# A change to a kernel

A Trainium2 kernel in Tile for eight cores. Each change is traced through the code before it is run; then its result is given, and at the end why.

## The inputs

From the reference program:

~~~python
kernel_name = 'mk_macaron_d1_jaxref_r8_150ebf'
_drawn_inputs = setup_float32
def setup_float32(seed: int=0):
    np.random.seed(seed)
    _w = jnp.asarray
    def _L0_attn_setup():
        import jax, jax.numpy as jnp
        import numpy as np
        B, S, E = (2, 512, 128)
        H = 16
        W = 32
        def _chunk3(x):
            prev = jnp.pad(x[:, :-1], ((0, 0), (1, 0), (0, 0), (0, 0), (0, 0)))
            nxt = jnp.pad(x[:, 1:], ((0, 0), (0, 1), (0, 0), (0, 0), (0, 0)))
            return jnp.stack([prev, x, nxt], axis=-1)
        key = jax.random.key(0)
        ks = jax.random.split(key, 4)
        hs = jax.random.normal(ks[0], (B, S, E), jnp.float32)
        def lin(k):
            kw, kb = jax.random.split(k)
            return (jax.random.normal(kw, (E, E), jnp.float32) * 0.02, jax.random.normal(kb, (E,), jnp.float32) * 0.02)
        Wq, bq = lin(ks[1])
        Wk, bk = lin(ks[2])
        Wv, bv = lin(ks[3])
        return {'hidden_states': hs, 'Wq': Wq, 'bq': bq, 'Wk': Wk, 'bk': bk, 'Wv': Wv, 'bv': bv}
    _L0_attn_in = _L0_attn_setup()
    def _L0_ffn_setup():
        import jax, jax.numpy as jnp
        import numpy as np
        D_MODEL = 128
        N_EXPERTS = 8
        TOP_K = 2
        HIDDEN = 4 * D_MODEL
        key = jax.random.key(0)
        ks = jax.random.split(key, 6)
        B, S = (2, 256)
        x = jax.random.normal(ks[0], (B, S, D_MODEL), dtype=jnp.float32)
        shared_w1 = jax.random.normal(ks[1], (HIDDEN, D_MODEL), dtype=jnp.float32) * 0.02
        shared_w2 = jax.random.normal(ks[2], (D_MODEL, HIDDEN), dtype=jnp.float32) * 0.02
        experts_w1 = jax.random.normal(ks[3], (N_EXPERTS, HIDDEN, D_MODEL), dtype=jnp.float32) * 0.02
        experts_w2 = jax.random.normal(ks[4], (N_EXPERTS, D_MODEL, HIDDEN), dtype=jnp.float32) * 0.02
        gate_w = jax.random.normal(ks[5], (N_EXPERTS, D_MODEL), dtype=jnp.float32) * 0.02
        return {'x': x, 'shared_w1': shared_w1, 'shared_w2': shared_w2, 'experts_w1': experts_w1, 'experts_w2': experts_w2, 'gate_w': gate_w}
    _L0_ffn_in = _L0_ffn_setup()
    _d = {'L0_attn_hidden_states': _L0_attn_in['hidden_states'], 'L0_attn_Wq': _L0_attn_in['Wq'], 'L0_attn_bq': _L0_attn_in['bq'], 'L0_attn_Wk': _L0_attn_in['Wk'], 'L0_attn_bk': _L0_attn_in['bk'], 'L0_attn_Wv': _L0_attn_in['Wv'], 'L0_attn_bv': _L0_attn_in['bv'], 'L0_ffn_shared_w1': _L0_ffn_in['shared_w1'], 'L0_ffn_shared_w2': _L0_ffn_in['shared_w2'], 'L0_ffn_experts_w1': _L0_ffn_in['experts_w1'], 'L0_ffn_experts_w2': _L0_ffn_in['experts_w2'], 'L0_ffn_gate_w': _L0_ffn_in['gate_w']}
    _x0 = _d['L0_attn_hidden_states']
    _d['L0_attn_hidden_states'] = jax.random.normal(jax.random.fold_in(jax.random.key(0), 1), (2, 1024, 128), dtype=_x0.dtype)
    del _x0
    return _d
def setup_float32(seed=0):
    import zlib
    import numpy as np
    out = dict(_drawn_inputs(seed))
    spreads = {}
    factors = {'L0_attn_Wq': 8.0,
     'L0_attn_bq': 26.34,
     'L0_attn_Wk': 8.0,
     'L0_attn_bk': 64.0,
     'L0_attn_bv': 2.703}
    for name, (base, spread) in spreads.items():
        noise = np.random.default_rng([zlib.crc32(name.encode()), seed]).standard_normal(out[name].shape)
        drawn = base * np.exp(spread * noise) if base else spread * noise
        out[name] = jnp.asarray(drawn.astype(out[name].dtype))
    for name, factor in factors.items():
        out[name] = (out[name] * factor).astype(out[name].dtype)
    return out
def setup_inputs():
    return {k: jnp.asarray(v).astype(jnp.bfloat16) for k, v in setup_float32(0).items()}
~~~

## The kernel

This version passes the check below.

~~~python
import numpy as np
import ml_dtypes
from concourse import bass, mybir
BF = mybir.dt.bfloat16
F32 = mybir.dt.float32
ALU = mybir.AluOpType
ACTF = mybir.ActivationFunctionType
AX = mybir.AxisListType
ENG = mybir.EngineType
NEG = -1.0e30
EPS = 1e-5
SCALE = float(1.0 / np.sqrt(8.0))
CH = {"A": [2, 3, 4, 5], "B": [0, 1, 6, 7]}
def input_shard_spec():
    return {"L0_attn_hidden_states": ("core_a", ("core_b", "hbm"), None)}
def _tables():
    bf = ml_dtypes.bfloat16
    c = np.zeros((128, 400), np.float32)
    c[:, :128] = np.eye(128)
    for q in range(128):
        if q % 32 < 4:
            c[q, 128 + q % 32] = -1.0
        for h in range(4):
            c[q, 144 + h * 32 + q % 32] = 1.0
        h = (q // 8) % 4
        c[q, 272 + 32 * h : 304 + 32 * h] = 1.0
    r = np.zeros((8, 128, 448), np.float32)
    for p in range(8):
        beg, end = p % 4 == 0, p % 4 == 3
        m = np.zeros((2, 32, 96), np.float32)
        for i in range(32):
            if beg:
                m[0, i, : 32 - i] = NEG
            if end:
                m[1, i, 95 - i :] = NEG
        for g in range(4):
            r[p, 32 * g : 32 * g + 32, :96] = m[0]
            r[p, 32 * g : 32 * g + 32, 96:192] = m[1]
        fl = np.ones(192, np.float32)
        if beg:
            fl[:32] = 0
        if end:
            fl[160:] = 0
        r[p, 0, 192:384] = fl - 1.0
        r[p, :, 384:416] = fl[0]
        r[p, :, 416:448] = fl[191]
    return c.astype(bf), r.astype(bf)
def kernel(tc, ins, outs):
    nc = tc.nc
    x = ins["L0_attn_hidden_states"][:, :, :].rearrange("b s d -> (b s) d")
    outr = outs[0][:, :, :].rearrange("b s d -> (b s) d").rearrange("(r q p t) d -> q p r (t d)", r=8, q=4, t=2)
    cnp, rnp = _tables()
    c_dram = nc.inline_tensor(cnp, name="c_tab")
    r_dram = nc.inline_tensor(rnp, name="r_tab")
    V, S, T, G = nc.vector, nc.scalar, nc.tensor, nc.gpsimd
    with (
        tc.sbuf_pool(name="const", bufs=1) as const,
        tc.sbuf_pool(name="work", bufs=3) as work,
        tc.psum_pool(name="psf", bufs=5) as psf,
        tc.psum_pool(name="psm", bufs=3) as psm,
        tc.manual_schedule(engines={ENG.PE, ENG.Activation, ENG.SP, ENG.DVE, ENG.Pool}),
    ):
        def bank(name, dt=F32, pool=None):
            pool = pool or psm
            return pool.tile([128, 512] if dt == F32 else [128, 1024], dt, name=name, tag="ps" + pool.name)
        def ct(shape, dt, name):
            return const.tile(shape, dt, name=name)
        xt = {k: ct([128, 128], BF, f"x{k}") for k in "BA"}
        nc.sync.dma_start(
            out=xt["B"][:], in_=x.rearrange("(q p) d -> q p d", q=4)[0:4:3, :, :]
        )
        nc.sync.dma_start(out=xt["A"][:], in_=x[64:192, :])
        sw = ct([128, 2, 512], BF, "sw")
        nc.scalar.dma_start(out=sw[:, 0, :], in_=ins["L0_ffn_shared_w1"][:, :].rearrange("(p j) d -> p (j d)", j=4))
        nc.scalar.dma_start(out=sw[:, 1, :], in_=ins["L0_ffn_shared_w2"][:, :])
        ident = ct([128, 128], BF, "ident")
        G.dma_start(out=ident[:], in_=c_dram[:, 0:128])
        gw = ct([8, 128], BF, "gw")
        G.dma_start(out=gw[:], in_=ins["L0_ffn_gate_w"][:, :])
        ew1, ew2 = ins["L0_ffn_experts_w1"], ins["L0_ffn_experts_w2"]
        swT = ct([128, 2, 512], BF, "swT")
        w1T = [[swT[:, 0, j * 128 : j * 128 + 128] for j in range(4)]]
        w2T = [[swT[:, 1, j * 128 : j * 128 + 128] for j in range(4)]]
        for a in range(0, 8, 2):
            t1 = ct([128, 1, 1024], BF, f"w1T{a}")
            t2 = ct([128, 4, 256], BF, f"w2T{a}")
            nc.sync.dma_start_transpose(out=t1[:], in_=ew1[a : a + 2, :, :].rearrange("e h d -> (e h) d"))
            nc.sync.dma_start_transpose(out=t2[:], in_=ew2[a : a + 2, :, :].rearrange("e d h -> (e d) h"))
            for i in range(2):
                w1T.append([t1[:, 0, i * 512 + j * 128 : i * 512 + j * 128 + 128] for j in range(4)])
                w2T.append([t2[:, j, i * 128 : i * 128 + 128] for j in range(4)])
        zero = ct([128, 512], BF, "zero")
        V.memset(zero[:], 0.0)
        mhalf = ct([128, 1], F32, "mhalf")
        G.memset(mhalf[:], -0.5)
        epst = ct([128, 1], F32, "epst")
        V.memset(epst[:], EPS)
        one = ct([128, 128], BF, "one")
        brow = ct([128, 3, 128], BF, "brow")
        G.memset(brow[:], 0.0)
        V.memset(one[:], 1.0)
        warm = ct([128, 1], F32, "warm")
        S.activation(warm[:], zero[:, 0:1], ACTF.Silu)
        def keep_busy(n, w=512):
            pw = bank("pw", pool=psf)
            for _ in range(n):
                T.matmul(pw[:, :w], lhsT=zero[:, :128], rhs=zero[:, :w], start=True, stop=True)
        def busy_with(p, n, lo=144):
            for _ in range(n):
                T.matmul(p[:, lo:512], lhsT=zero[:, :128], rhs=zero[:, lo:512], start=True, stop=True)
        keep_busy(6)
        class Ln:
            def __init__(self, xin):
                self.x = xin
                self.st = work.tile([128, 6], F32, name="st")
                self.mv = work.tile([128, 2], F32, name="mv")
                self.rs = work.tile([128, 1], F32, name="rs")
            def stats(self):
                V.bn_stats(self.st[:], self.x)
            def aggr(self):
                V.bn_aggr(self.mv[:], self.st[:])
            def rstd(self):
                V.tensor_scalar_add(self.rs[:], self.mv[:, 1:2], EPS)
                G.tensor_tensor(self.rs[:], self.rs[:], mhalf[:], ALU.pow)
            def std(self):
                S.activation(self.rs[:], self.mv[:, 1:2], ACTF.Sqrt, bias=epst[:])
            def recip(self):
                V.reciprocal(self.rs[:], self.rs[:])
            def norm(self):
                self.xn = work.tile([128, 128], BF, name="xn")
                V.tensor_scalar(self.xn[:], self.x, self.mv[:, 0:1], self.rs[:, 0:1], ALU.subtract, ALU.mult)
            def flip(self):
                pt = bank("pt", BF)
                T.transpose(pt[:, :128], self.xn[:], ident[:])
                return pt[:, :128]
        gwT = ct([128, 8], BF, "gwT")
        def gates(xs, name):
            R = []
            for k, xnT in xs:
                p = bank("plg")
                T.matmul(p[:, :8], lhsT=xnT, rhs=gwT[:], start=True, stop=True)
                l = work.tile([128, 8], F32, name="l")
                V.tensor_copy(l[:], p[:, :8])
                R.append([k, l])
            for r in R:
                v = work.tile([128, 8], F32, name="v")
                V.max(v[:], r[1][:])
                r.append(v)
            for r in R:
                d = work.tile([128, 1], F32, name="d")
                V.tensor_sub(d[:], r[2][:, 0:1], r[2][:, 1:2])
                r.append(d)
            return R, name
        def gates_tanh(st):
            for r in st[0]:
                th = work.tile([128, 1], F32, name="th")
                S.activation(th[:], r[3][:], ACTF.Tanh, scale=0.5)
                r[3] = th
        def gates_end(st):
            R, name = st
            for r in R:
                k, l, v, th = r
                h2 = work.tile([128, 1], F32, name="h2")
                V.tensor_scalar(h2[:], th[:], -0.25, 0.25, ALU.mult, ALU.add)
                a = work.tile([128, 8], F32, name="a")
                V.tensor_scalar(a[:], l[:], v[:, 0:1], th[:, 0:1], ALU.is_ge, ALU.mult)
                r += [h2, a]
            for k, l, v, th, h2, a in R:
                V.tensor_scalar(a[:], a[:], 0.5, h2[:, 0:1], ALU.mult, ALU.add)
            out = {}
            for k, l, v, th, h2, a in R:
                g = ct([128, 8], F32, f"{name}{k}")
                V.scalar_tensor_tensor(g[:], l[:], v[:, 1:2], a[:], ALU.is_ge, ALU.mult)
                out[k] = g
            return out
        class Ffn:
            def __init__(self, lead=2):
                self.q, self.lead = [], lead
            def push(self, e, xnT, acc_in, acc_out, g):
                hp = bank("hp", pool=psf)
                for j in range(4):
                    T.matmul(hp[:, j * 128 : (j + 1) * 128], lhsT=w1T[e][j], rhs=xnT, start=True, stop=True)
                s = work.tile([128, 512], BF, name="s", bufs=4)
                S.activation(s[:], hp[:], ACTF.Silu)
                self.q.append((e, s, acc_in, acc_out, g))
                if len(self.q) > self.lead:
                    self.pop()
            def pop(self):
                e, s, acc_in, acc_out, g = self.q.pop(0)
                eo = bank("eo", pool=psf)
                for j in range(4):
                    T.matmul(eo[:, :128], lhsT=s[:, j * 128 : (j + 1) * 128], rhs=w2T[e][j], start=j == 0, stop=j == 3)
                sc = 0.5 if e == 0 else g()[:, e - 1 : e]
                V.scalar_tensor_tensor(acc_out, eo[:, :128], sc, acc_in, ALU.mult, ALU.add)
        xnT = {k: ct([128, 128], BF, f"xnT{k}") for k in "BA"}
        acc1 = {k: ct([128, 128], F32, f"acc1{k}") for k in "BA"}
        lnB, lnA = Ln(xt["B"][:]), Ln(xt["A"][:])
        lnB.stats()
        lnB.aggr()
        lnB.rstd()
        lnA.stats()
        lnA.aggr()
        lnB.norm()
        lnA.rstd()
        def prep_shared(m):
            p = bank("psw", BF, pool=psf)
            for j in range(4):
                src = sw[:, 0, j * 128 : (j + 1) * 128] if m == 0 else sw[:, 1, :].rearrange("p (a j) -> p j a", j=4)[:, j, :]
                T.transpose(p[:, j * 128 : (j + 1) * 128], src, ident[:])
            S.copy(swT[:, m, :], p[:, :512])
        prep_shared(0)
        ptB = lnB.flip()
        V.tensor_copy(xnT["B"][:], ptB)
        prep_shared(1)
        wn = ct([128, 3, 128], BF, "wn")
        for i, n in enumerate("qkv"):
            G.dma_start(out=wn[:, i, :], in_=ins[f"L0_attn_W{n}"][:, :])
        for i, n in enumerate("qkv"):
            G.dma_start(out=brow[0:1, i, :], in_=ins[f"L0_attn_b{n}"][:].rearrange("(o p) -> o p", o=1))
        pid = nc.gpsimd.partition_id()
        cst = ct([128, 272], BF, "cst")
        G.dma_start(out=cst[:], in_=c_dram[:, 128:400])
        sel = cst[:, 0:4]
        hot = cst[:, 16:144]
        hmask = cst[:, 144:272].rearrange("p (o h q) -> p o h q", o=1, h=4)
        rk = ct([128, 448], BF, "rk")
        G.dma_start(out=rk[:], in_=r_dram[bass.ds(pid, 1), :, :].rearrange("a p c -> (a p) c"))
        absent = rk[:, 192:384]
        vaug = {k: ct([96, 4, 16, 9], BF, f"vaug{k}") for k in "AB"}
        mx = {k: ct([128, 4, 32], BF, f"mx{k}") for k in "AB"}
        for k in "AB":
            G.memset(vaug[k][:], 1.0)
            G.memset(mx[k][:], 0.0)
        wT = ct([128, 3, 128], BF, "wT")
        bcv = ct([128, 130], F32, "bcv")
        bc, bvb = bcv[:, 0:2], bcv[:, 2:130]
        f1 = Ffn()
        gt = {}
        gst = None
        for e in range(9):
            for k in "BA":
                if e == 0 and k == "A":
                    lnA.norm()
                    ptA = lnA.flip()
                    V.tensor_copy(xnT["A"][:], ptA)
                    p = bank("pg", BF)
                    T.transpose(p[:, :8], gw[:], ident[:8, :8])
                    V.tensor_copy(gwT[:], p[:, :8])
                f1.push(e, xnT[k][:], xt[k][:] if e == 0 else acc1[k][:], acc1[k][:], (lambda k=k: gt[k]))
                if e == 0 and k == "A":
                    gst = gates([(q, xnT[q][:]) for q in "BA"], "g1")
                    gates_tanh(gst)
                if e == 1 and k == "A":
                    gt = gates_end(gst)
            if e == 3:
                p = bank("pwq", BF)
                for i in range(3):
                    T.transpose(p[:, i * 128 : (i + 1) * 128], wn[:, i, :], ident[:])
                V.tensor_copy(wT[:], p[:, :384].rearrange("p (i c) -> p i c", i=3))
        x2T = ct([128, 256], BF, "x2T")
        x2E = ct([128, 192], BF, "x2E")
        hb = ct([128, 2, 32], BF, "hb")
        ev = ct([128, 8, 64], BF, "ev")
        with tc.collective(replica_groups=[list(range(8))], shared_outs=[ev[:]], sems=1) as cc:
            (recv,) = cc.sems
            lnB, lnA = Ln(acc1["B"][:]), Ln(acc1["A"][:])
            f1.pop()
            lnB.stats()
            f1.pop()
            lnB.aggr()
            lnB.std()
            lnA.stats()
            lnA.aggr()
            lnA.std()
            S.activation(warm[:], zero[:, 0:1], ACTF.Exp)
            p = bank("pbc")
            for i in range(2):
                T.matmul(p[:, i : i + 1], lhsT=brow[:, i, :], rhs=one[:, 0:1], start=True, stop=True)
            T.matmul(p[:, 2:130], lhsT=one[:], rhs=brow[:, 2, :], start=True, stop=True)
            lnB.recip()
            lnA.recip()
            lnB.norm()
            lnA.norm()
            keep_busy(4)
            ptB = lnB.flip()
            V.tensor_copy(x2E[:, 32:160], ptB)
            ptA = lnA.flip()
            V.tensor_copy(x2T[:, 64:192], ptA)
            V.tensor_copy(hb[:], x2E[:, 32:160].rearrange("p (a t) -> p a t", a=4)[:, 0:4:3, :])
            S.copy(bcv[:], p[:, 0:130])
            pqA = bank("pq")
            T.matmul(pqA[:, :128], lhsT=brow[:, 0, :], rhs=one[:], start=True, stop=False)
            cc.remote_dma_broadcast_einops(
                ev[:], hb[:].rearrange("p a t -> p (a t)"), remote_sem=recv, repeat="R p f -> S p R f"
            )
            G.tensor_copy(x2T[:, 0:64], x2E[:, 32:96])
            G.tensor_copy(x2T[:, 192:256], x2E[:, 96:160])
            cc.wait_inc(recv, 16, acquire=[ev[:]])
        kT = ct([128, 256], BF, "kT")
        kE = ct([128, 192], BF, "kE")
        qbd = {k: ct([128, 4, 4, 32], BF, f"qbd{k}") for k in "AB"}
        qs = ct([128, 4, 1, 32], BF, "qs")
        def project_q(k):
            p = pqA if k == "A" else bank("pq")
            rhs = x2T[:, 64:192] if k == "A" else x2E[:, 32:160]
            T.matmul(p[:, :128], lhsT=wT[:, 0, :], rhs=rhs, start=k == "B", stop=True)
            q = p[:, :128].rearrange("p (c o q) -> p c o q", c=4, o=1)
            if k == "B":
                S.activation(qs[:], q, ACTF.Identity, bias=bcv[:, 0:1])
                q = qs[:]
            return q
        def mask_q(k, q):
            (V if k == "A" else G).tensor_tensor(
                qbd[k][:], q.to_broadcast([128, 4, 4, 32]), hmask.to_broadcast([128, 4, 4, 32]), ALU.mult
            )
        def win(c, t, tE):
            if c == 0:
                return tE[:, 0:96]
            if c == 7:
                return tE[:, 96:192]
            return t[:, 32 * (c - 1) : 32 * (c - 1) + 96]
        def project_v(k, p):
            for i, c in enumerate(CH[k]):
                edge = {0: 0, 7: 1}.get(c)
                o = p[:96, i * 128 : (i + 1) * 128]
                T.matmul(o, lhsT=win(c, x2T, x2E), rhs=wT[:, 2, :], start=k == "A" or i == 0, stop=k == "A")
                if edge is not None:
                    T.matmul(
                        o, lhsT=absent[:, edge * 96 : edge * 96 + 96], rhs=brow[:, 2, :], start=False, stop=i == 3
                    )
            return p
        def copy_v(k, p):
            S.copy(vaug[k][:, :, :, 0:8], p[:96, :].rearrange("p (c h d) -> p c h d", c=4, h=16))
        def q_rows(k, r, i):
            return qbd[k][r, i, :, :].rearrange("p h q -> p (h q)")
        def max_mm(k, g):
            r = slice(32 * g, 32 * g + 32)
            pa = bank("pa", pool=psf)
            for i, c in enumerate(CH[k]):
                edge = {0: 0, 7: 1}.get(c)
                o = pa[:, i * 96 : (i + 1) * 96]
                if edge is not None:
                    T.matmul(o, lhsT=hot[r, :], rhs=rk[r, edge * 96 : edge * 96 + 96], start=True, stop=False)
                T.matmul(o, lhsT=q_rows(k, r, i), rhs=win(c, kT, kE)[r, :], start=edge is None, stop=True)
            return pa
        def max_red(k, g, pa):
            V.tensor_reduce(mx[k][:, g, 0:4], pa[:, :384].rearrange("p (c k) -> p c k", c=4), AX.X, ALU.max)
        P = {k: [ct([96, 4, 128], BF, f"P{k}{g}") for g in range(4)] for k in "AB"}
        nm = {k: [ct([128, 128], BF, f"nm{k}{u}") for u in range(2)] for k in "AB"}
        def score_mm(k, g, pb=None):
            r = slice(32 * g, 32 * g + 32)
            pb = pb or bank("pb", pool=psf)
            for i, c in enumerate(CH[k]):
                edge = {0: 0, 7: 1}.get(c)
                o = pb[:96, i * 128 : (i + 1) * 128]
                T.matmul(o, lhsT=win(c, kT, kE)[r, :], rhs=q_rows(k, r, i), start=i == 0, stop=False)
                if edge is not None:
                    T.matmul(o, lhsT=rk[r, edge * 96 : edge * 96 + 96], rhs=hot[r, :], start=False, stop=False)
            return pb
        def flip_max(k, u):
            c = 128 * (2 * "AB".index(k) + u)
            T.transpose(pm[:, c : c + 128], mx[k][:].rearrange("p g c -> p (g c)"), ident[:])
        def copy_max(k, u):
            r, c = slice(64 * u, 64 * u + 64), 128 * (2 * "AB".index(k) + u)
            V.tensor_copy(nm[k][u][r, :], pm[r, c : c + 128])
        def exp_pair(k, u, pb):
            for g in (2 * u, 2 * u + 1):
                r = slice(32 * g, 32 * g + 32)
                for i in range(4):
                    T.matmul(
                        pb[g][:96, i * 128 : (i + 1) * 128],
                        lhsT=sel[r, i : i + 1].to_broadcast([32, 96]), rhs=nm[k][u][r, :],
                        start=False, stop=i == 3,
                    )
            for g in (2 * u, 2 * u + 1):
                S.activation(P[k][g][:].rearrange("p c k -> p (c k)"), pb[g][:96, :], ACTF.Exp, scale=SCALE)
        acc2 = {k: ct([128, 128], F32, f"acc2{k}") for k in "BA"}
        def pv_mm(k, po, gs):
            for g in gs:
                for h in range(4 * g, 4 * g + 4):
                    for i in range(4):
                        T.matmul(
                            po[32 * i : 32 * i + 32, h * 9 : h * 9 + 9],
                            lhsT=P[k][g][:, i, (h % 4) * 32 : (h % 4) * 32 + 32],
                            rhs=vaug[k][:, i, h, :], start=True, stop=True,
                            tile_position=(0, 32 * i),
                        )
        def pv_rec(k, po):
            pov = po[:, :144].rearrange("p (h d) -> p h d", d=9)
            rec = work.tile([128, 16, 1], F32, name="rec")
            V.reciprocal(rec[:], pov[:, :, 8:9])
            return pov, rec
        def pv_mul(pov, rec):
            at = work.tile([128, 16, 8], F32, name="at")
            V.tensor_tensor(at[:], pov[:, :, 0:8], rec[:].to_broadcast([128, 16, 8]), ALU.mult)
            return at
        def pv_add(k, at):
            V.tensor_add(acc2[k][:], at[:].rearrange("p h d -> p (h d)"), acc1[k][:])
        mask_q("A", project_q("A"))
        p = bank("pk")
        T.matmul(p[:, 0:64], lhsT=wT[:, 1, :], rhs=x2E[:, 32:96], start=True, stop=True)
        T.matmul(p[:, 192:256], lhsT=wT[:, 1, :], rhs=x2E[:, 96:160], start=True, stop=True)
        T.matmul(p[:, 64:192], lhsT=wT[:, 1, :], rhs=x2T[:, 64:192], start=True, stop=True)
        S.activation(kT[:], p[:, :256], ACTF.Identity, bias=bcv[:, 1:2])
        keep_busy(2)
        q = project_q("B")
        lo, hi = (pid + 7) % 8, (pid + 1) % 8
        G.tensor_tensor(
            x2E[:, 0:32], ev[:, bass.ds(lo, 1), 32:64].rearrange("p a t -> p (a t)"), rk[:, 384:416], ALU.mult
        )
        G.tensor_tensor(
            x2E[:, 160:192], ev[:, bass.ds(hi, 1), 0:32].rearrange("p a t -> p (a t)"), rk[:, 416:448], ALU.mult
        )
        mask_q("B", q)
        for k in "AB":
            G.tensor_tensor(acc1[k][:], acc1[k][:], bvb, ALU.add)
        pa = [max_mm("A", g) for g in range(4)]
        pb = {0: score_mm("A", 0)}
        copy_v("A", project_v("A", bank("pv")))
        max_red("A", 0, pa[0])
        max_red("A", 1, pa[1])
        pb[1] = score_mm("A", 1)
        p = bank("pke")
        T.matmul(p[:, :192], lhsT=wT[:, 1, :], rhs=x2E[:], start=True, stop=False)
        T.matmul(p[:, :192], lhsT=brow[:, 1, :], rhs=absent, start=False, stop=True)
        S.activation(kE[:], p[:, :192], ACTF.Identity, bias=bcv[:, 1:2])
        pvB = bank("pv")
        pm = bank("pm", BF)
        flip_max("A", 0)
        copy_v("B", project_v("B", pvB))
        max_red("A", 2, pa[2])
        copy_max("A", 0)
        max_red("A", 3, pa[3])
        pbB0 = bank("pb")
        busy_with(pbB0, 1, 0)
        exp_pair("A", 0, pb)
        pb[2] = score_mm("A", 2)
        pb[3] = score_mm("A", 3)
        pa = [max_mm("B", 0)]
        flip_max("A", 1)
        max_red("B", 0, pa[0])
        copy_max("A", 1)
        busy_with(pbB0, 1, 0)
        pa.append(max_mm("B", 1))
        max_red("B", 1, pa[1])
        pbB = {0: score_mm("B", 0, pbB0)}
        poA = bank("po")
        busy_with(poA, 1)
        exp_pair("A", 1, pb)
        busy_with(poA, 1)
        pa.append(max_mm("B", 2))
        flip_max("B", 0)
        busy_with(poA, 1)
        max_red("B", 2, pa[2])
        copy_max("B", 0)
        pa.append(max_mm("B", 3))
        max_red("B", 3, pa[3])
        pv_mm("A", poA, (0, 1))
        pb = pbB
        pb[1] = score_mm("B", 1)
        exp_pair("B", 0, pb)
        pv_mm("A", poA, (2, 3))
        flip_max("B", 1)
        lnA, lnB = Ln(acc2["A"][:]), Ln(acc2["B"][:])
        pov, rec = pv_rec("A", poA)
        copy_max("B", 1)
        at = pv_mul(pov, rec)
        pb[2] = score_mm("B", 2)
        pb[3] = score_mm("B", 3)
        exp_pair("B", 1, pb)
        pv_add("A", at)
        lnA.stats()
        lnA.aggr()
        lnA.rstd()
        x3T = {k: ct([128, 128], BF, f"x3T{k}") for k in "BA"}
        poB = bank("po")
        busy_with(poB, 4)
        pv_mm("B", poB, (0, 1, 2))
        pv_mm("B", poB, (3,))
        lnA.norm()
        V.tensor_copy(x3T["A"][:], lnA.flip())
        acc3 = {k: ct([128, 128], F32, f"acc3{k}") for k in "BA"}
        mine = {k: ct([128, 128], BF, f"mine{k}") for k in "BA"}
        f2 = Ffn()
        g2 = {}
        def push2(k, e):
            f2.push(
                e, x3T[k][:], acc2[k][:] if e == 0 else acc3[k][:],
                mine[k][:] if e == 8 else acc3[k][:], (lambda k=k: g2[k][k]),
            )
        def gather(k):
            every = ct([64, 8, 2, 128], BF, f"every{k}")
            with tc.collective(replica_groups=[list(range(8))], shared_outs=[every[:]], sems=1) as cc:
                (recv,) = cc.sems
                cc.remote_dma_broadcast_einops(
                    every[:], mine[k][:].rearrange_multi_partition("(p t) f -> p t f", t=2), remote_sem=recv,
                    repeat="R p t f -> S p R t f",
                )
                cc.wait_inc(recv, 16, acquire=[every[:]])
            src = every[:].rearrange("p r t f -> p r (t f)")
            nc.sync.dma_start(out=outr[1 if k == "A" else 0, :, :, :], in_=src[0:32, :, :])
            (nc.sync if k == "A" else nc.scalar).dma_start(
                out=outr[2 if k == "A" else 3, :, :, :], in_=src[32:64, :, :]
            )
        push2("A", 0)
        p = bank("plg")
        T.matmul(p[:, :8], lhsT=x3T["A"][:], rhs=gwT[:], start=True, stop=True)
        l = work.tile([128, 8], F32, name="l")
        v = work.tile([128, 8], F32, name="v")
        d = work.tile([128, 1], F32, name="d")
        V.tensor_copy(l[:], p[:, :8])
        pov, rec = pv_rec("B", poB)
        V.max(v[:], l[:])
        at = pv_mul(pov, rec)
        V.tensor_sub(d[:], v[:, 0:1], v[:, 1:2])
        gst = ([["A", l, v, d]], "g2")
        gates_tanh(gst)
        pv_add("B", at)
        push2("A", 1)
        g2["A"] = gates_end(gst)
        lnB.stats()
        push2("A", 2)
        lnB.aggr()
        lnB.rstd()
        for e in range(3, 9):
            push2("A", e)
            if e == 6:
                lnB.norm()
                V.tensor_copy(x3T["B"][:], lnB.flip())
            if e == 7:
                gst = gates([("B", x3T["B"][:])], "g2")
                gates_tanh(gst)
            if e == 8:
                g2["B"] = gates_end(gst)
        for e in range(9):
            push2("B", e)
            if e == 2:
                gather("A")
        f2.pop()
        f2.pop()
        gather("B")
~~~

## The check

Each version is built for the chip and then run in the instruction-level simulator with its race detector on. The run must end, and the outputs must be finite and agree with the reference within bounds. A version can fail by a data race, a semaphore race, a deadlock, NaN or inf, wrong values, a read of memory that it has not written, or a refusal by the build. The simulator fills memory that was never written with NaN and refuses most reads of bytes that still belong to an earlier tile. Tile gives a tile its slot at its first write; tiles of one tag take their slots in the order in which the code first writes them, while other ready work may be reordered; a deadlock over slots is found when the kernel is built.

## Change 1, to the kernel above

~~~diff
--- before.py
+++ after.py
@@ -346,7 +346,7 @@
         def max_red(k, g, pa):
             V.tensor_reduce(mx[k][:, g, 0:4], pa[:, :384].rearrange("p (c k) -> p c k", c=4), AX.X, ALU.max)
         P = {k: [ct([96, 4, 128], BF, f"P{k}{g}") for g in range(4)] for k in "AB"}
-        nm = {k: [ct([128, 128], BF, f"nm{k}{u}") for u in range(2)] for k in "AB"}
+        nm = {k: ct([128, 4, 32], BF, f"nm{k}") for k in "AB"}
         def score_mm(k, g, pb=None):
             r = slice(32 * g, 32 * g + 32)
             pb = pb or bank("pb", pool=psf)
@@ -358,20 +358,23 @@
                     T.matmul(o, lhsT=rk[r, edge * 96 : edge * 96 + 96], rhs=hot[r, :], start=False, stop=False)
             return pb
         def flip_max(k, u):
-            c = 128 * (2 * "AB".index(k) + u)
-            T.transpose(pm[:, c : c + 128], mx[k][:].rearrange("p g c -> p (g c)"), ident[:])
-        def copy_max(k, u):
-            r, c = slice(64 * u, 64 * u + 64), 128 * (2 * "AB".index(k) + u)
-            V.tensor_copy(nm[k][u][r, :], pm[r, c : c + 128])
+            V.transpose(
+                nm[k][:, 2 * u : 2 * u + 2, :].rearrange("p g c -> p (g c)"),
+                mx[k][:, 2 * u : 2 * u + 2, :].rearrange("p g c -> p (g c)"),
+            )
+        def sub_max(k, u, pb):
+            for i in range(4):
+                for t in range(4):
+                    for l in range(2):
+                        b = (t + 2 * l) % 4
+                        g, r = 2 * u + l, slice(32 * b, 32 * b + 32)
+                        T.matmul(
+                            pb[g][:96, i * 128 + 32 * b : i * 128 + 32 * b + 32],
+                            lhsT=sel[r, i : i + 1].to_broadcast([32, 96]), rhs=nm[k][r, g, :],
+                            start=False, stop=i == 3 and t == 3,
+                        )
         def exp_pair(k, u, pb):
-            for g in (2 * u, 2 * u + 1):
-                r = slice(32 * g, 32 * g + 32)
-                for i in range(4):
-                    T.matmul(
-                        pb[g][:96, i * 128 : (i + 1) * 128],
-                        lhsT=sel[r, i : i + 1].to_broadcast([32, 96]), rhs=nm[k][u][r, :],
-                        start=False, stop=i == 3,
-                    )
+            sub_max(k, u, pb)
             for g in (2 * u, 2 * u + 1):
                 S.activation(P[k][g][:].rearrange("p c k -> p (c k)"), pb[g][:96, :], ACTF.Exp, scale=SCALE)
         acc2 = {k: ct([128, 128], F32, f"acc2{k}") for k in "BA"}
@@ -424,49 +427,37 @@
         T.matmul(p[:, :192], lhsT=wT[:, 1, :], rhs=x2E[:], start=True, stop=False)
         T.matmul(p[:, :192], lhsT=brow[:, 1, :], rhs=absent, start=False, stop=True)
         S.activation(kE[:], p[:, :192], ACTF.Identity, bias=bcv[:, 1:2])
-        pvB = bank("pv")
-        pm = bank("pm", BF)
+        pvB = project_v("B", bank("pv"))
         flip_max("A", 0)
-        copy_v("B", project_v("B", pvB))
         max_red("A", 2, pa[2])
-        copy_max("A", 0)
         max_red("A", 3, pa[3])
-        pbB0 = bank("pb")
-        busy_with(pbB0, 1, 0)
         exp_pair("A", 0, pb)
         pb[2] = score_mm("A", 2)
         pb[3] = score_mm("A", 3)
         pa = [max_mm("B", 0)]
+        pa.append(max_mm("B", 1))
+        copy_v("B", pvB)
         flip_max("A", 1)
         max_red("B", 0, pa[0])
-        copy_max("A", 1)
-        busy_with(pbB0, 1, 0)
-        pa.append(max_mm("B", 1))
         max_red("B", 1, pa[1])
-        pbB = {0: score_mm("B", 0, pbB0)}
+        exp_pair("A", 1, pb)
+        pa.append(max_mm("B", 2))
+        pa.append(max_mm("B", 3))
+        flip_max("B", 0)
+        max_red("B", 2, pa[2])
+        pb = [score_mm("B", g, bank("pb")) for g in range(2)]
         poA = bank("po")
-        busy_with(poA, 1)
-        exp_pair("A", 1, pb)
-        busy_with(poA, 1)
-        pa.append(max_mm("B", 2))
-        flip_max("B", 0)
-        busy_with(poA, 1)
-        max_red("B", 2, pa[2])
-        copy_max("B", 0)
-        pa.append(max_mm("B", 3))
+        busy_with(poA, 2)
+        pv_mm("A", poA, (0, 1))
         max_red("B", 3, pa[3])
-        pv_mm("A", poA, (0, 1))
-        pb = pbB
-        pb[1] = score_mm("B", 1)
         exp_pair("B", 0, pb)
         pv_mm("A", poA, (2, 3))
-        flip_max("B", 1)
         lnA, lnB = Ln(acc2["A"][:]), Ln(acc2["B"][:])
         pov, rec = pv_rec("A", poA)
-        copy_max("B", 1)
+        flip_max("B", 1)
         at = pv_mul(pov, rec)
-        pb[2] = score_mm("B", 2)
-        pb[3] = score_mm("B", 3)
+        pb.append(score_mm("B", 2))
+        pb.append(score_mm("B", 3))
         exp_pair("B", 1, pb)
         pv_add("A", at)
         lnA.stats()
@@ -474,7 +465,7 @@
         lnA.rstd()
         x3T = {k: ct([128, 128], BF, f"x3T{k}") for k in "BA"}
         poB = bank("po")
-        busy_with(poB, 4)
+        busy_with(poB, 3)
         pv_mm("B", poB, (0, 1, 2))
         pv_mm("B", poB, (3,))
         lnA.norm()
~~~

### Trace

1. Hunks in the diff's order.
 - `nm[k]` changes from two [128, 128] tiles to one [128, 4, 32] bf16 tile.
 - `flip_max` becomes a VectorE transpose from `mx` to `nm`, and `copy_max` goes.
 - `sub_max` is new: 32 matmuls per call, K=32, N=32, into `pb[2u]` and `pb[2u+1]`. `exp_pair` calls it.
 - In the schedule, bank `pm` goes and `pbB0` with its fillers goes. `copy_v("B", pvB)` moves later. B's `pb` becomes a list whose first two banks come from pool `psm`.
 - `busy_with(poA, 2)` and `busy_with(poB, 3)` replace the earlier fillers.

2. Does the VectorE transpose give the layout that `sub_max` reads? The Trainium skill's VectorE page says that this transpose works on independent 32×32 blocks. For u=0 the operand is [128, 64], a 4×2 grid of blocks, so `nm[32b+c, g, q] = mx[32b+q, g, c]`. In `mx` the partition is h*32+q, because `q_rows` orders columns as (h q) and `max_mm` uses that as lhsT. Block b is therefore head b of group g. Both operands are bf16 in SBUF and both sizes are multiples of 32, so the form is legal.

3. Are all rows of `nm` defined? `max_red` writes columns 0:4 of each g, and `G.memset(mx[k][:], 0.0)` fills the other 28. Rows 4..31 of each `nm` block become zeros, and no NaN enters the product.

4. Is the subtraction numerically right? `_tables` sets `c[q, 128 + q % 32] = -1.0` for q%32 < 4, so `sel[32b+i, i]` is -1 and the other rows of that column in the block are 0. For i=0, t=0, l=0: b=0, g=2u, and columns 0:32 receive `-mx[q, g, 0]`. For i=1, t=2, l=1: b=0, g=2u+1, and columns 128:160 are written. For i=3, t=3, l=1: b=(3+2)%4=1, and columns 416:448 are written. As t runs over 0..3, b takes each of 0..3 once for each l, so all 128 columns of every i are covered exactly once. The values are right if every add lands.

5. Do the written-bits hold? `score_mm` starts the bank with `start=i == 0` and covers all four 128-column ranges with M=96. `sub_max` uses `start=False`, so each matmul adds. The last matmul per bank (i=3, t=3) has stop set, ahead of the Exp reads. No second start falls into these banks between.

6. Which row tiles write one bank? The Trainium skill's TensorE page says the row tile follows the operands' start partition in SBUF. In the old code `score_mm` takes `r = slice(32 * g, 32 * g + 32)`, and the old `exp_pair` used the same r for `pb[g]`. Each score bank met only row tile 32g.
 The new code takes `b = (t + 2 * l) % 4`, `r = slice(32 * b, 32 * b + 32)`, and writes `pb[g]`. For u=0, i=0 the issue order is:
 - pb[0], row tile 0
 - pb[1], row tile 64
 - pb[0], row tile 32
 - pb[1], row tile 96
 - pb[0], row tile 64
 - pb[1], row tile 0
 - pb[0], row tile 96
 - pb[1], row tile 32

 Bank `pb[0]` thus takes writes from all four row tiles, on partitions 0..95, hence the same quadrants 0, 1 and 2 each time.

7. Does anything order those writes? All are on the PE queue, with no other engine between and so no semaphore. Program order gives in-order start and end, but the TensorE page says that matmuls in distinct row groups run concurrently, with starts about 4 ns apart. The PSUM page of the Trainium skill says different row tiles may not access one bank at the same time, that software must keep them apart, and that two such writes into one bank × quadrant raise a collision or give silently wrong sums. Automatic dependency tracking leaves two TensorE instructions with queue order only, which is not enough across row tiles.

8. Does the alternation of l close this? It puts one matmul on the other bank between two writes to the same bank. That intervening matmul uses a third row tile (64 between 0 and 32), so it neither blocks nor waits for either. Write 1 (row tile 0, pb[0]) and write 3 (row tile 32, pb[0]) remain unordered as far as the hardware goes. One short matmul is spacing, not synchronisation. At the change of i the case recurs: pb[0] row tile 96 is followed, one matmul later, by pb[0] row tile 0.

9. Is there also a conflict with `score_mm`? `score_mm("A", 1)` writes pb[1] from row tile 32. Its group is separated from `sub_max` by full-height matmuls such as `project_v`, and `sub_max` depends on VectorE's transpose. The conflict inside `sub_max` needs no help from it, and occurs in all four calls.

10. Slots in `psf` (5). paA0–3 and pb0 fill it. pb1 takes paA0's slot, pb2 paA1's, pb3 paA2's, and paB0 paA3's. paB1 takes pb0's after the first Exp pair, and paB2 and paB3 take slots whose last readers, in `exp_pair` or `max_red`, are written before them. Score banks B2 and B3 likewise take slots whose last readers are written before them. No release lies behind its waiter.

11. Slots in `psm` (3). pvA, pke and pvB are followed by B's pb0 (pvA's slot, freed by `copy_v("A", ...)`), pb1 (pke's, freed by the `kE` activation) and poA (pvB's, freed by the earlier `copy_v("B", pvB)`). poB waits for B's first Exp, which is already issued. No cycle.

12. Order of the maxima. `flip_max("A", 0)` follows reductions 0 and 1, `flip_max("A", 1)` follows 2 and 3, `flip_max("B", 0)` follows B0 and B1, and `flip_max("B", 1)` follows `max_red("B", 3, pa[3])`. Each reads finished columns, and VectorE-to-PE waits are generated for `nm`. `pb.append` gives indices 2 and 3 for `exp_pair("B", 1, pb)`. The fillers on poA and poB touch columns 144:512, which `pv_rec` does not read.

13. Weighing. Layout, signs, accumulation flags, slots and reduction order all hold. One fault stands: `sub_max` sends K=32 matmuls from four row tiles into the same bank and quadrants with only queue order between them. It is met first in `exp_pair("A", 0, pb)`. The forecast is a PSUM conflict reported as a race; the remaining doubt is whether the detector counts the one-matmul spacing as enough.

Verdict before the run: it fails with a data race (chance of passing: 27 in 100).

### Result

The version failed with a data race.

~~~text
concourse.bass_interp.WorkerRaceCondition: Worker process crashed during simulation: 1 (exit code 1), 2 (exit code 1), 3 (exit code 1), 4 (exit code 1), 5 (exit code 1), 6 (exit code 1), 7 (exit code 1), 8 (exit code 1)
Worker 1 raised bass_rust.PsumBankConflict: PSUM bank conflict (core 0): PE WRITE(pb_612) and the earlier PE WRITE(pb_612) both use PSUM bank 4, partitions 0-31, and nothing orders them: the earlier instruction is PE instruction #422 and engine PE is only synchronized with PE instructions through #382. PSUM collision: two Tensor Engine matmuls from different row tiles (stationary operands at SBUF partitions 32 and 64, tiling mode 32x128) write the same PSUM bank quadrant (partitions 0-95 and 0-95) without ordering. The PE array runs different row tiles of one tiling mode concurrently; on trn2  [cut]
Prior Instruction I-616 :  PE Matmult out=[dt.float32@pb_612_set+384:[[512, 96], [1, 128]]] in=[dt.bfloat16@qbdA_546_set+16768:[[512, 32], [1, 128]], dt.bfloat16@kT_544_set+8320:[[256, 32], [1, 96]]] start_tensor_calc=False stop_tensor_calc=False tile_size=(32, 128) tile_position=(32, 0) ldweights=False  update:S[PE_88]+=4 layer=timed_kernel
Current Instruction I-632 :  PE Matmult out=[dt.float32@pb_612_set+64:[[512, 96], [1, 32]]] in=[dt.bfloat16@nmA_557_set+8224:[[128, 32], [1, 32]], dt.bfloat16@cst_200_set+17408:[[272, 32], [0, 96]]] start_tensor_calc=False stop_tensor_calc=False tile_size=(32, 128) tile_position=(64, 0) ldweights=False  layer=timed_kernel
Prior Instruction Traceback:
File "kernel.py", line 425, in kernel
pb[1] = score_mm("A", 1)
File "kernel.py", line 356, in score_mm
T.matmul(o, lhsT=win(c, kT, kE)[r, :], rhs=q_rows(k, r, i), start=i == 0, stop=False)
~~~

## Trying a fix

The earlier write, I-616, is the last matmul of `score_mm("A", 1)`: row tile 32, columns 384:512 of bank `pb[1]`. The current one, I-632, is in `sub_max` at i=0, t=0, l=1: b=2, g=1, row tile 64, columns 64:96 of the same bank. PE is synchronized only through #382, short of #422. The VectorE transpose waits for the maxima, not for that score. Step 9 dismissed this pair; the alternation in steps 6 to 8 adds others inside `sub_max`. The set-off is `r = slice(32 * b, 32 * b + 32)`, where the old code kept row tile 32g. The message's tail is cut. A repair must stop the corrections from being small row tiles. A full-height stationary operand can pick row 32b+i by itself, which keeps the VectorE transpose.

~~~diff
--- before.py
+++ after.py
@@ -348,4 +348,6 @@
         P = {k: [ct([96, 4, 128], BF, f"P{k}{g}") for g in range(4)] for k in "AB"}
         nm = {k: ct([128, 4, 32], BF, f"nm{k}") for k in "AB"}
+        nid = ct([128, 128], BF, "nid")
+        V.tensor_scalar(nid[:], ident[:], -1.0, 0.0, ALU.mult, ALU.add)
         def score_mm(k, g, pb=None):
             r = slice(32 * g, 32 * g + 32)
@@ -368,8 +370,8 @@
                     for l in range(2):
                         b = (t + 2 * l) % 4
-                        g, r = 2 * u + l, slice(32 * b, 32 * b + 32)
+                        g, c = 2 * u + l, 32 * b + i
                         T.matmul(
                             pb[g][:96, i * 128 + 32 * b : i * 128 + 32 * b + 32],
-                            lhsT=sel[r, i : i + 1].to_broadcast([32, 96]), rhs=nm[k][r, g, :],
+                            lhsT=nid[:, c : c + 1].to_broadcast([128, 96]), rhs=nm[k][:, g, :],
                             start=False, stop=i == 3 and t == 3,
                         )
~~~

Column 32b+i of `nid` holds -1 in that row alone, so each full-height matmul adds `-mx[32b+q, g, i]` to the same columns as before; every other row of `nm` is finite and meets a zero. All 32 corrections share one row position. `nid` adds 256 bytes per partition. The main risk is that score banks first written from row tiles 32, 64 and 96 now meet a write in another tiling mode; the message limits its rule to one mode, which favours a pass. Chance of passing: 77 in 100.

The patched version passed the check.

The patch cures the fault: all 32 corrections of a call are full-height, so no second 32-row tile writes a score bank. The run confirms that the check accepts the mode change and the values; the patched version was not run on a chip. "A repair must stop the corrections from being small row tiles" is too strong: K=32 matmuls kept at row tile 32g, as in the old `exp_pair` with its TensorE transpose, would also do. Given up: the 32-row corrections.

## Why change 1 failed

The deciding rule comes from the message and from the Trainium skill's PSUM page: different row tiles of one tiling mode may not write one bank quadrant unordered, and TensorE queue order does not order them. Before the change, `exp_pair` kept `r` at `32 * g` for `pb[g]`, the row tile from which `score_mm` writes that bank, so no second 32-row tile met it.

On a chip the reported pair, eight full-height matmuls apart, is likely harmless. Inside `sub_max`, writes to one bank from different row tiles stand one short matmul apart; the page measured collisions for such writes, so harm is likely (not run).

The trace in hindsight. Steps 6 and 7 decided it: four row tiles in one bank with queue order only. The pair reported first is another one, which step 9 closed wrongly with "separated from `sub_max` by full-height matmuls". Two `pke` and six `project_v("B")` matmuls lie between, and the check does not count them as ordering.

Step 6, in "Each score bank met only row tile 32g", leaves out that `busy_with(pbB0, 1, 0)` wrote B's first bank full-height, in another tiling mode but also from start partition 0.

The failing run settles the doubt of step 13 only in part, since it stopped before the one-matmul alternation. The patched version passes with score banks opened by 32-row tiles and then written full-height, with no semaphore added between.

To carry over. When a change alters the start partitions of matmul operands, list the row tile of every write into each PSUM bank and quadrant, including the earlier group that opened it; queue order does not order writes to one bank quadrant from different row tiles of one tiling mode.
